# A change to a kernel

A Trainium2 kernel in raw Bass. Each change is traced through the code before it is run; then its result is given, and at the end why.

## The inputs

The reference program's inputs, by name, type and shape:

~~~text
x: float32 [8192, 64]
adj: float32 [8192, 8192]
L0_gnn_u: float32 [8192, 64]
L1_gnn_W: float32 [128, 64]
L1_gnn_b: float32 [64]
L2_gnn_W: float32 [64, 64]
L3_gnn_W: float32 [64, 128]
~~~

## The kernel

This version passes the check below. Parts that the changes do not touch are left out, as marked.

~~~python
from contextlib import ExitStack
import concourse.bass as bass
from concourse import mybir
N = 8192
F = 64
P = 128
TILES = N // P
ROWS = 16
LAST = ROWS - 1
TPR = TILES // ROWS
COLS = TPR * P
FEATS = TPR * F
# ... lines 13 to 15 left out
HEAD = 4
LAYERS = 4
# ... lines 18 to 21 left out
DEFER = [12, 12, 6, 6, 6, 6, 6, 4, 2] + [0] * 7
SINGLES = [list(range(LAST, b, -1)) for b in range(ROWS)]
DEFERRED = [SINGLES[b][:DEFER[b]] for b in range(ROWS)]
FIRST_A = (((3, 1), (1, 1)), ((3, 2), (2, 1)), ((3, 3), (2, 2)))
FIRST_C = (((0, 0), (1, 0)), ((3, 0), (2, 0)))
# ... lines 27 to 31 left out
HEAD_PLACE = {2: upper, 3: lower}
GROUPS_AFTER = {b: [] for b in range(HEAD, ROWS)}
for quad in range(3):
    pending = list(range(4 * quad + 3))
    for b in range(4 * quad + 4, 4 * quad + 8):
        share = -(-len(pending) // (4 * quad + 8 - b))
        GROUPS_AFTER[b] = [(quad, r) for r in pending[:share]]
        pending = pending[share:]
FINAL_ROWS = [0, 1, 14, 13, 12] + list(range(2, 12))
# ... lines 41 to 57 stand in the diff
    BANK_UP[b] = BANK_UP[b + 5]
BANK_DOWN = {3: 0, 1: 3, 2: 2, 0: 4} | {b: (1, 0, 2)[(b - HEAD) % 3] for b in range(HEAD, ROWS)}
GROUP_BANKS = (3, 4)
# ... lines 61 to 75 left out
PLACE = {key: n for n, key in enumerate(RING_LOADS)}
DIAGS = {key: n for n, key in enumerate(key for key in LOADS if key[0] == "diag")}
def units_let_go():
    out = list(RING_LOADS)
    for phase in (2, 3):
        at = PLACE[(phase, *HEAD_PLACE[phase](FIRST_A[0][0]))]
# ... lines 82 to 89 left out
def gnn_stack(nc, x_in, u_in, stream_in, w1_in, b1_in, w2_in, w3_in, x_out):
# ... lines 91 to 95 left out
    with ctx:
        def sbuf(name, shape):
            return ctx.enter_context(nc.sbuf_tensor(name, shape, fp32))
        def psum(name, shape):
            return ctx.enter_context(nc.psum_tensor(name, shape, fp32))
        def sem(name):
            return ctx.enter_context(nc.semaphore(name))
# ... lines 103 to 105 left out
        ring = [sbuf(f"ring{i}", [P, UNIT]) for i in range(RING)]
        diag = [sbuf(f"diag{i}", [P, UNIT]) for i in range(2)]
        y = sbuf("y", [P, ROWS * COLS])
        row_sum = sbuf("row_sum", [P, UNIT])
        row_total = [sbuf(f"row_total{i}", [P, COLS]) for i in range(2)]
# ... lines 111 to 122 stand in the diff
        rooted = sbuf("rooted", [P, TILES // QUARTERS])
        inverse = sbuf("inverse", [P, TILES // QUARTERS])
        deg_to_root = sbuf("deg_to_root", [P, TPR])
# ... lines 126 to 138 stand in the diff
        gp_step = sem("gp_step")
        unit_loaded = [sem(f"unit_loaded{i}") for i in range(RING)]
        diag_loaded = [sem(f"diag_loaded{i}") for i in range(2)]
        unit_freed = sem("unit_freed")
        unit_summed = sem("unit_summed")
        diag_used = sem("diag_used")
        diag_plus_one = sem("diag_plus_one")
        diag_freed = sem("diag_freed")
# ... lines 147 to 154 stand in the diff
        total_ready = sem("total_ready")
        deg_done = sem("deg_done")
# ... lines 157 to 164 stand in the diff
        h_ready = sem("h_ready")
        out_stored = sem("out_stored")
        block = ctx.enter_context(nc.Block())
        def own(buf, b):
            return buf[:, b * FEATS:(b + 1) * FEATS]
        def own_y(b, half=None):
            rows = slice(0, P) if half is None else slice(half * F, (half + 1) * F)
            return y[rows, b * COLS:(b + 1) * COLS]
        def half_of(bank, half):
            return acc[bank][half * F:(half + 1) * F, :]
        def by_tile(ap):
            return ap.rearrange("p (t f) -> p t f", f=F)
        def of_row(buf, b):
            return buf[:, b * TPR:(b + 1) * TPR]
# ... lines 179 to 189 left out
        def freed(key):
            return unit_freed, FREED[key] + 1
        def diag_let_go(phase, b):
# ... lines 193 to 200 stand in the diff
            for q in PROLOGUE:
                part = slice(q * quarter, (q + 1) * quarter)
                sp.dma_start(x[:, part], x_in[:, part]).then_inc(xu_loaded[q], 16)
                sp.dma_start(u[:, part], u_in[:, part]).then_inc(xu_loaded[q], 16)
            for key in LOADS:
# ... lines 206 to 210 left out
                else:
                    n = PLACE[key]
                    if n >= RING:
                        before = RING_LOADS[n - RING]
                        sp.wait_ge(*freed(before))
# ... lines 216 to 219 left out
        @block.gpsimd
        def _(gp):
            nc.gpsimd.memset(own_y(LAST, 1), 0.0).then_inc(gp_step, 1)
# ... lines 223 to 230 stand in the diff
            nc.gpsimd.affine_select(out=below[:, 0, :], in_=below[:, 0, :], compare_op=ALU.not_equal,
                                    fill=1.0, base=0, pattern=[[-1, F]],
                                    channel_multiplier=1).then_inc(gp_step, 1)
            gp.wait_ge(gp_step, 3)
            nc.gpsimd.affine_select(out=below[:, 0, :], in_=below[:, 0, :], compare_op=ALU.not_equal,
                                    fill=1.0, base=-F, pattern=[[-1, F]],
                                    channel_multiplier=1).then_inc(consts_ready, 1)
            gp.wait_ge(z_done, rank(1, LAST) + 1)
            nc.gpsimd.memset(own_y(LAST, 1), 0.0).then_inc(last_zeroed, 1)
            for b in ORDER[3]:
                gp.wait_ge(h_ready, QUARTERS + rank(3, b) + 1)
                gp.dma_start(x_out[:, b * FEATS:(b + 1) * FEATS], own(x, b)).then_inc(out_stored, 16)
# ... lines 243 to 255 stand in the diff
                nonlocal roots
                roots += 1
                act.wait_ge(root_asked, roots)
                nc.scalar.activation(out, in_, ACT.Sqrt).then_inc(root_done, 1)
            def norm_root():
                root(rooted[:, 0:TPR], to_root[:, 0:TPR])
            def degree_root():
                root(deg_rooted[:, :], deg_to_root[:, :])
            def copy_y(b, bank, half):
                nc.scalar.copy(own_y(b, 0), half_of(bank, half)).then_inc(y_copied, 1)
# ... lines 266 to 284 stand in the diff
                if b > 0:
                    norm_root()
                    if not DEFER[b - 1]:
                        degree_root()
                if b == LAST:
                    for r in (14, 13, 12, 11):
                        copy_hT(1, r)
# ... lines 292 to 298 stand in the diff
                    act.wait_ge(*freed((1, b, b - 1)))
                if b < LAST:
                    copy_y_both(b, b % 2, 2 + b % 2)
                else:
                    copy_y(b, b % 2, 0)
# ... lines 304 to 347 stand in the diff
            copy_y(0, BANK_DOWN[0], 0)
            copy_y(1, BANK_DOWN[1], 1)
            act.wait_ge(head_done, 4 + 4)
            copy_y(2, BANK_DOWN[2], 1)
            copy_y(3, BANK_DOWN[3], 0)
# ... lines 353 to 386 stand in the diff
                return nc.tensor.matmul(half_of(bank, half), h[layer % 2][:, J * F:(J + 1) * F], moving,
                                        start=start, stop=stop)
            def await_unit(key, *layers):
                pe.wait_ge(*loaded(key))
                for layer in layers:
                    pe.wait_ge(*state(layer, key[2]))
            def alone(key, layer, low, high, first, last_low, last_high):
                for k in (0, 2):
                    J = key[2] * TPR + k
                    mm(low, 0, layer, J, source_tile(slot(key), k), first and k == 0, last_low and k == 2)
                    done = mm(high, 1, layer, J + 1, source_tile(slot(key), k + 1),
                              first and k == 0, last_high and k == 2)
                done.then_inc(unit_freed, 1)
            def both(key, layer, bank, first, first_next, last, last_next):
                for k in range(TPR):
                    J = key[2] * TPR + k
                    mm(bank, 0, layer, J, source_tile(slot(key), k), first and k == 0, last and k == TPR - 1)
                    done = mm(bank, 1, layer + 1, J, source_tile(slot(key), k),
                              first_next and k == 0, last_next and k == TPR - 1)
                done.then_inc(unit_freed, 1)
# ... lines 407 to 418 stand in the diff
                    pe.wait_ge(z_taken, n)
                for t in range(TPR):
# ... lines 421 to 461 stand in the diff
                    at = (b * TPR + t) * F
                    nc.tensor.matmul(half_of(bank, half)[:, t * P:(t + 1) * P], h[0][:, at:at + F], ident[:, :],
                                     start=False, stop=False)
            def head_first(phase, step, behind=None):
                banks = BANK_UP if phase == 2 else BANK_DOWN
                for k in range(TPR):
                    for half, job in enumerate(step):
                        b, g = HEAD_PLACE[phase](job)
                        key = (phase, b, g)
                        if k == 0:
                            await_unit(key, phase - 1)
                        done = mm(banks[b], half, phase - 1, g * TPR + k, source_tile(slot(key), k),
                                  k == 0 and job[1] == min(job[0], 1), k == TPR - 1 and job[1] == 0)
                        if k == TPR - 1 and job[1] == 0:
                            done.then_inc(head_done, 1)
                    if k == 1 and behind is not None:
                        behind()
            def head_second(phase, step, behind=None):
                banks = BANK_UP if phase == 2 else BANK_DOWN
                for k in range(TPR):
                    for half, job in enumerate(step):
# ... lines 483 to 486 left out
                        done = mm(banks[b], half, phase, g * TPR + k, source_tile(slot(key), k),
                                  k == 0 and job[1] == 0, k == TPR - 1 and job[1] == job[0])
                        if k == TPR - 1:
                            done.then_inc(unit_freed, 1)
                    if k == 1 and behind is not None:
                        behind()
            pe.wait_ge(consts_ready, 1)
# ... lines 494 to 500 stand in the diff
                    if i == 0 and b > 0:
                        finish(0, b - 1)
                        sum_degrees(1, b - 1)
                if b >= 2:
                    pe.wait_ge(part_copied, PARTS.index((1, b - 2)) + 1)
                for g in range(b - 1):
                    await_unit((1, b, g), 0, 1)
                    both((1, b, g), 0, low, b == LAST and g == 0, g == 0, False, False)
# ... lines 509 to 521 stand in the diff
                        mm(low, 0, 0, k, source_tile(diag_slot(1, b), k), False, k == 2)
                        done = mm(high, 1, 0, k + 1, source_tile(diag_slot(1, b), k + 1), False, k == 2)
                    done.then_inc(diag_used, 1)
                else:
                    pe.wait_ge(diag_plus_one, b)
                    pe.wait_ge(*state(1, b - 1))
                    for k in range(TPR):
                        used = mm(low, 0, 0, b * TPR + k, source_tile(diag_slot(1, b), k), False, False)
                        done = mm((b - 1) % 2, 1, 1, (b - 1) * TPR + k, source_tile(diag_slot(1, b - 1), k),
                                  b == 1 and k == 0, k == TPR - 1)
                    used.then_inc(diag_used, 1)
# ... lines 533 to 538 stand in the diff
            head_first(2, FIRST_A[2])
            pe.wait_ge(diag_plus_one, ROWS)
            pe.wait_ge(*state(1, LAST))
            for k in (0, 1):
                J = LAST * TPR + k
                mm(1, 1, 1, J, source_tile(diag_slot(1, LAST), k), False, k == 1)
# ... lines 545 to 551 stand in the diff
            head_second(2, SECOND_D[2], behind=lambda: finish(1, 12))
# ... lines 553 to 572 stand in the diff
            head_first(3, FIRST_A[2])
            add_self(BANK_DOWN[1], 1, 1)
            add_self(BANK_DOWN[3], 0, 3)
            add_self(BANK_DOWN[2], 1, 2)
            head_first(3, FIRST_C[0], behind=lambda: add_self(BANK_DOWN[0], 0, 0))
# ... lines 578 to 581 left out
            head_second(3, SECOND_D[2], behind=lambda: finish(2, 3))
            head_second(3, SECOND_D[3])
            head_second(3, SECOND_D[4])
            unfinished = []
# ... lines 586 to 598 stand in the diff
                    if unfinished:
# ... lines 600 to 609 stand in the diff
                    mm(bank, 0, 2, b * TPR + k, source_tile(diag_slot(3, b), k), False, False)
                    if b > HEAD:
                        done = mm(BANK_DOWN[b - 1], 1, 3, (b - 1) * TPR + k, source_tile(diag_slot(3, b - 1), k),
                                  False, k == TPR - 1)
                if b > HEAD:
                    done.then_inc(diag_freed, 1)
# ... lines 616 to 618 left out
                for quad, r in GROUPS_AFTER[b]:
                    n = GROUPS.index((quad, r))
                    if n < 2:
# ... lines 622 to 628 stand in the diff
                        alone((4, r, g), 3, GROUP_BANKS[n % 2], GROUP_BANKS[n % 2], g == sources[0],
                              g == sources[-1], g == sources[-1])
                        if unfinished:
                            finish(2, unfinished.pop())
# ... lines 633 to 639 stand in the diff
                        mm(bank, 1, 3, J, source_tile(diag_slot(3, LAST), k), False, k == 1)
                        done = mm(bank, 0, 3, J + 2, source_tile(diag_slot(3, LAST), k + 2), k == 0, k == 1)
                    done.then_inc(diag_freed, 1)
                    finish(3, ended.pop())
# ... lines 644 to 660 stand in the diff
            finish(3, ended.pop())
        @block.vector
        def _(dve):
            steps = 0
            roots = 0
            def chain(instruction):
                nonlocal steps
                steps += 1
                instruction.then_inc(dve_step, 1)
                dve.wait_ge(dve_step, steps)
            def spread(ap):
                return ap.unsqueeze(2).to_broadcast([P, ap.shape[1], F])
            def ask_root(out, in_, scale, offset):
                nonlocal roots
                roots += 1
                nc.vector.tensor_scalar(out, in_, scale, offset, ALU.mult, ALU.add).then_inc(root_asked, 1)
            def ask_root_of(out, in_, least):
# ... lines 678 to 684 stand in the diff
                                                     in1=by_tile(xs), op0=ALU.mult, op1=ALU.add))
# ... lines 686 to 691 stand in the diff
                size = TILES * F // QUARTERS
                part = slice(q * size, (q + 1) * size)
                cen, sq = row_sum[:, 0:size], row_sum[:, size:2 * size]
                n = TILES // QUARTERS
# ... lines 696 to 700 left out
                nc.vector.scalar_tensor_tensor(out=h[0][:, part], in0=u[:, part], scalar=P_DROP, in1=h[0][:, part],
                                               op0=ALU.is_ge, op1=ALU.mult).then_inc(h_ready, 1)
            def take_z(layer, b):
                dve.wait_ge(z_done, rank(layer, b) + 1)
                return Z[:, :]
            def z_read(layer, b, instruction):
                n = rank(layer, b)
                instruction.then_inc(z_taken, 1)
                dve.wait_ge(z_taken, n + 1)
            def scaled_z(layer, b, scales):
# ... lines 711 to 719 stand in the diff
                                               scalar=0.0, in1=spread(v), op0=ALU.max,
                                               op1=ALU.mult).then_inc(h_ready, 1)
                dve.wait_ge(*state(layer + 1, b))
            def end_layer_0(b):
# ... lines 724 to 742 stand in the diff
                next_states(2, b)
            def end_layer_3(b):
                scaled_z(3, b, deg_inverse)
                nc.vector.tensor_tensor(own(x, b), z_sb[:, :], own(x, b), ALU.add).then_inc(h_ready, 1)
                dve.wait_ge(h_ready, QUARTERS + rank(3, b) + 1)
            def sum_unit(key, count):
                dve.wait_ge(*loaded(key))
                before = row_sum[:, :] if count > 1 else slot(count_first)[:, :]
                nc.vector.tensor_tensor(row_sum[:, :], before, slot(key)[:, :],
                                        ALU.add).then_inc(unit_summed, 1 if count > 1 else 2)
# ... lines 753 to 756 left out
            def fold(phase, b):
# ... lines 758 to 762 left out
                nc.vector.tensor_tensor(row_total[n % 2][:, :], row_sum[:, 0:COLS], row_sum[:, COLS:2 * COLS],
                                        ALU.add).then_inc(total_ready, 1)
                dve.wait_ge(total_ready, n + 1)
            def add_one(b):
# ... lines 767 to 771 left out
                nc.vector.tensor_tensor(last, last, ident[:, :], ALU.add).then_inc(diag_plus_one, 1)
            def degrees(phase, b):
# ... lines 774 to 776 left out
                if phase == 1:
                    nc.vector.tensor_scalar(deg, DEG, 1.0, None, ALU.add).then_inc(deg_taken, 1)
                else:
                    nc.vector.tensor_tensor(deg, DEG, deg, ALU.add).then_inc(deg_taken, 1)
                dve.wait_ge(deg_taken, n + 1)
                if phase == 1 and DEFER[b]:
# ... lines 783 to 817 stand in the diff
                if b > 0:
                    end_layer_0(b - 1)
                    degrees(1, b - 1)
                units = [(1, b, g) for g in SINGLES[b][DEFER[b]:] + list(range(b))]
                count_first = units[0]
                for i, key in enumerate(units[1:], 1):
                    if i == 1:
                        dve.wait_ge(*loaded(count_first))
# ... lines 826 to 846 stand in the diff
                    dve.wait_ge(*loaded(count_first))
                    for i, key in enumerate(units[1:], 1):
# ... lines 849 to 868 stand in the diff
                fold_group(3, r)
                end_layer_3(r)
# ... lines 871 to 892 left out
~~~

## The check

Each version is built for the chip and then run in the instruction-level simulator with its race detector on. The run must end, and the outputs must be finite and agree with the reference within bounds. A version can fail by a data race, a semaphore race, a deadlock, NaN or inf, wrong values, a read of memory that it has not written, or a refusal by the build. The simulator fills memory that was never written with NaN and refuses most reads of bytes that still belong to an earlier tile.

## Change 1, to the kernel above

~~~diff
--- before.py
+++ after.py
@@ -41,17 +41,16 @@
 GROUPS = [qr for b in range(HEAD, ROWS) for qr in GROUPS_AFTER[b]] + [(3, r) for r in FINAL_ROWS]
 def group_sources(quad, r):
     return [g for g in range(4 * quad, 4 * quad + 4) if g > r]
-def opens_row(quad, r):
-    return quad == (r + 1) // 4
 ORDER = (list(range(ROWS)), list(range(LAST, -1, -1)), list(range(ROWS)),
          [0, 1, 15, 14, 13, 12] + list(range(2, 12)))
 def rank(layer, b):
     return layer * ROWS + ORDER[layer].index(b)
 PARTS = ([(1, b) for b in range(LAST)] + [(2, b) for b in range(LAST - 1, -1, -1)] +
          [(3, b) for b in range(LAST)])
-TOPS_LATE = {4: [0], 5: [1, 2], 6: [3, 4]} | {b: [b - 2] for b in range(7, ROWS)}
-TOPS = ([(1, b) for b in (14, 13, 12, 11, 15, 10, 9, 8, 7, 6, 5, 4, 3, 2, 1, 0)] +
+TURNS_LATE = {4: [0], 5: [1, 2], 6: [3, 4]} | {b: [b - 2] for b in range(7, ROWS)}
+TURNS = ([(1, b) for b in (14, 13, 12, 11, 15, 10, 9, 8, 7, 6, 5, 4, 3, 2, 1, 0)] +
         [(3, b) for b in range(ROWS)])
+TURNS_EARLY = {7: 14, 8: 13, 9: 12, 11: 11}
 DEGREES = [(1, b) for b in range(ROWS)] + [(2, b) for b in range(LAST, -1, -1) if DEFER[b]]
 BANK_UP = {13: 0, 12: 2, 11: 4, 14: 3, 10: 1}
 for b in range(9, -1, -1):
@@ -111,12 +110,10 @@
         z_sb = sbuf("z_sb", [P, FEATS])
         centred = sbuf("centred", [P, FEATS])
         squares = sbuf("squares", [P, FEATS])
-        top_sb = [sbuf(f"top_sb{i}", [P, FEATS]) for i in range(5)]
-        hT = [sbuf(f"hT{i}", [P, 2 * P]) for i in range(2)]
+        scaled = [sbuf(f"scaled{i}", [P, FEATS]) for i in range(2)]
         ident = sbuf("ident", [P, P])
         ones = sbuf("ones", [P, 1])
         below = sbuf("below", [P, LAYERS, F])
-        above = sbuf("above", [P, LAYERS, 2 * F])
         bias = sbuf("bias", [P, F])
         mean = sbuf("mean", [P, TILES // QUARTERS])
         to_root = sbuf("to_root", [P, TILES // QUARTERS])
@@ -126,13 +123,14 @@
         deg_rooted = sbuf("deg_rooted", [P, TPR])
         degree = sbuf("degree", [P, TILES])
         deg_clipped = sbuf("deg_clipped", [P, TILES])
+        deg_clipped_inverse = sbuf("deg_clipped_inverse", [P, TILES])
         deg_inverse = sbuf("deg_inverse", [P, TILES])
         deg_rsqrt = sbuf("deg_rsqrt", [P, TILES])
         acc = [psum(f"acc{i}", [P, COLS]) for i in range(5)]
         Z = psum("Z", [P, FEATS])
-        TOP = psum("TOP", [P, FEATS])
-        HT_DEG = psum("HT_DEG", [P, 2 * P + TPR])
-        HT, DEG = HT_DEG[:, 0:2 * P], HT_DEG[:, 2 * P:2 * P + TPR]
+        HT_bank = psum("HT", [P, 2 * P])
+        DEG_bank = psum("DEG", [P, TPR])
+        HT, DEG = HT_bank[:, :], DEG_bank[:, :]
         xu_loaded = [sem(f"xu_loaded{q}") for q in range(QUARTERS)]
         weights_loaded = sem("weights_loaded")
         consts_ready = sem("consts_ready")
@@ -147,8 +145,8 @@
         head_done = sem("head_done")
         y_copied = sem("y_copied")
         part_copied = sem("part_copied")
-        group_copied = sem("group_copied")
         group_folded = sem("group_folded")
+        last_copied = sem("last_copied")
         last_zeroed = sem("last_zeroed")
         z_done = sem("z_done")
         z_taken = sem("z_taken")
@@ -157,8 +155,8 @@
         deg_taken = sem("deg_taken")
         hT_done = sem("hT_done")
         hT_copied = sem("hT_copied")
-        top_done = sem("top_done")
-        top_taken = sem("top_taken")
+        scaled_ready = sem("scaled_ready")
+        sums_ready = sem("sums_ready")
         root_asked = sem("root_asked")
         root_done = sem("root_done")
         dve_step = sem("dve_step")
@@ -193,8 +191,9 @@
             return diag_freed, DIAGS["diag", phase, b] + 1
         def state(layer, b):
             return h_ready, 1 + PROLOGUE.index(b // TPR) if layer == 0 else QUARTERS + rank(layer - 1, b) + 1
-        def opened(quad, r):
-            return sum(opens_row(*group) for group in GROUPS[:GROUPS.index((quad, r)) + 1])
+        def gathered(layer, b):
+            place = ORDER[layer].index(b) + 1
+            return (sums_ready, place) if layer == 1 else (y_copied, place + layer // 2 * ROWS)
         @block.sync
         def _(sp):
             quarter = TILES * F // QUARTERS
@@ -223,8 +222,7 @@
             gp.wait_ge(gp_step, 1)
             nc.gpsimd.memset(ident[:, :], 0.0)
             nc.gpsimd.memset(ones[:, :], 1.0)
-            nc.gpsimd.memset(below[:, 0, :], 0.0)
-            nc.gpsimd.memset(above[:, :, :], 0.0).then_inc(gp_step, 1)
+            nc.gpsimd.memset(below[:, 0, :], 0.0).then_inc(gp_step, 1)
             gp.wait_ge(gp_step, 2)
             nc.gpsimd.affine_select(out=ident[:, :], in_=ident[:, :], compare_op=ALU.not_equal, fill=1.0,
                                     base=0, pattern=[[-1, P]], channel_multiplier=1)
@@ -243,13 +241,12 @@
             gp.wait_ge(out_stored, 16 * ROWS)
         @block.scalar
         def _(act):
-            act.wait_ge(consts_ready, 1)
-            for half in (slice(0, F), slice(F, 2 * F)):
-                act.dma_start(above[half, 1, half], w1_in[0:F, :]).then_inc(weights_loaded, 16)
-                act.dma_start(above[half, 3, half], w3_in[0:F, :]).then_inc(weights_loaded, 16)
-                act.dma_start(below[half, 1, :], w1_in[F:2 * F, :]).then_inc(weights_loaded, 16)
-                act.dma_start(below[half, 2, :], w2_in).then_inc(weights_loaded, 16)
-                act.dma_start(below[half, 3, :], w3_in[F:2 * F, :]).then_inc(weights_loaded, 16)
+            act.dma_start(below[0:F, 1, :], w1_in[F:2 * F, :]).then_inc(weights_loaded, 16)
+            act.dma_start(below[F:2 * F, 1, :], w1_in[0:F, :]).then_inc(weights_loaded, 16)
+            act.dma_start(below[0:F, 2, :], w2_in).then_inc(weights_loaded, 16)
+            act.dma_start(below[F:2 * F, 2, :], w2_in).then_inc(weights_loaded, 16)
+            act.dma_start(below[0:F, 3, :], w3_in[F:2 * F, :]).then_inc(weights_loaded, 16)
+            act.dma_start(below[F:2 * F, 3, :], w3_in[0:F, :]).then_inc(weights_loaded, 16)
             act.dma_start(bias[:, :], b1_in.to_broadcast([P, F])).then_inc(weights_loaded, 16)
             roots = 0
             def root(out, in_):
@@ -266,19 +263,15 @@
             def copy_y_both(b, low, high):
                 nc.scalar.copy(own_y(b, 0), half_of(low, 0))
                 nc.scalar.copy(own_y(b, 1), half_of(high, 1)).then_inc(y_copied, 1)
-            def copy_part(b, bank, half):
-                nc.scalar.copy(own_y(b, 1), half_of(bank, half)).then_inc(part_copied, 1)
+            def copy_part(layer, b, bank, half):
+                nc.scalar.copy(own_y(b, 1 if layer == 2 else 0), half_of(bank, half)).then_inc(part_copied, 1)
             def copy_hT(layer, b):
-                n = TOPS.index((layer, b))
-                act.wait_ge(hT_done, n + 1)
-                if n >= 2:
-                    act.wait_ge(top_done, n - 1)
-                nc.scalar.copy(hT[n % 2][:, :], HT).then_inc(hT_copied, 1)
-            def copy_group(quad, r):
-                act.wait_ge(*freed((4, r, group_sources(quad, r)[-1])))
-                act.wait_ge(z_done, rank(2, r) + 1)
-                bank = GROUP_BANKS[GROUPS.index((quad, r)) % 2]
-                nc.scalar.copy(own_y(r, 0), half_of(bank, 0)).then_inc(group_copied, 1)
+                act.wait_ge(hT_done, TURNS.index((layer, b)) + 1)
+                by_parity = own_y(b, 1).rearrange("p (k l n) -> p l k n", k=2, l=2)
+                for parity in range(2):
+                    turned = HT[parity * F:(parity + 1) * F, :].rearrange("p (k n) -> p k n", k=2)
+                    done = nc.scalar.copy(by_parity[:, parity], turned)
+                done.then_inc(hT_copied, 1)
             for _ in PROLOGUE:
                 root(rooted[:, :], to_root[:, :])
             for b in range(ROWS):
@@ -292,7 +285,7 @@
                 if b > 0:
                     act.wait_ge(*diag_let_go(1, b - 1))
                     act.wait_ge(z_done, rank(0, b - 1) + 1)
-                    copy_part(b - 1, (b - 1) % 2, 1)
+                    copy_part(1, b - 1, (b - 1) % 2, 1)
                 if b == 0:
                     act.wait_ge(diag_used, 1)
                 else:
@@ -304,44 +297,35 @@
             norm_root()
             degree_root()
             act.wait_ge(*diag_let_go(1, LAST))
-            copy_y_both(15, 1, 1)
-            copy_hT(1, 15)
-            act.wait_ge(head_done, 1)
-            copy_y(14, BANK_UP[14], 0)
-            act.wait_ge(head_done, 2)
-            copy_y(13, BANK_UP[13], 1)
-            norm_root()
-            norm_root()
-            act.wait_ge(head_done, 4)
-            copy_y(12, BANK_UP[12], 1)
-            copy_y(11, BANK_UP[11], 0)
-            norm_root()
-            norm_root()
+            nc.scalar.copy(own_y(LAST, 0), half_of(1, 0)).then_inc(last_copied, 1)
+            copy_hT(1, LAST)
+            for _ in range(4):
+                norm_root()
             act.wait_ge(*freed((2, 14, 15)))
-            copy_part(14, BANK_UP[14], 1)
+            copy_part(2, 14, BANK_UP[14], 1)
             norm_root()
             norm_root()
             act.wait_ge(*freed((2, 13, 14)))
-            copy_part(13, BANK_UP[13], 0)
+            copy_part(2, 13, BANK_UP[13], 0)
             norm_root()
             norm_root()
             act.wait_ge(*freed((2, 12, 13)))
-            copy_part(12, BANK_UP[12], 0)
+            copy_part(2, 12, BANK_UP[12], 0)
             act.wait_ge(*freed((2, 11, 12)))
-            copy_part(11, BANK_UP[11], 1)
+            copy_part(2, 11, BANK_UP[11], 1)
+            norm_root()
+            norm_root()
             for b in range(LAST - 1 - HEAD, -1, -1):
                 if b < LAST - 1 - HEAD:
                     act.wait_ge(z_done, rank(1, b + 1) + 1)
-                    copy_part(b + 1, BANK_UP[b + 1], 1)
-                copy_hT(1, b)
-                norm_root()
-                norm_root()
+                    copy_part(2, b + 1, BANK_UP[b + 1], 1)
+                    norm_root()
+                    norm_root()
                 if DEFER[b]:
                     degree_root()
-                act.wait_ge(*freed((2, b, b + 1)))
-                copy_y(b, BANK_UP[b], 0)
+                copy_hT(1, b)
             act.wait_ge(z_done, rank(1, 0) + 1)
-            copy_part(0, BANK_UP[0], 1)
+            copy_part(2, 0, BANK_UP[0], 1)
             norm_root()
             norm_root()
             act.wait_ge(head_done, 4 + 2)
@@ -353,34 +337,28 @@
             norm_root()
             norm_root()
             act.wait_ge(*freed((3, 0, 0)))
-            copy_part(0, BANK_DOWN[0], 1)
+            copy_part(3, 0, BANK_DOWN[0], 1)
             norm_root()
             act.wait_ge(*freed((3, 1, 1)))
-            copy_part(1, BANK_DOWN[1], 0)
+            copy_part(3, 1, BANK_DOWN[1], 0)
             norm_root()
             act.wait_ge(*freed((3, 2, 2)))
-            copy_part(2, BANK_DOWN[2], 0)
+            copy_part(3, 2, BANK_DOWN[2], 0)
             act.wait_ge(*freed((3, 3, 3)))
-            copy_part(3, BANK_DOWN[3], 1)
+            copy_part(3, 3, BANK_DOWN[3], 1)
             for b in range(HEAD, ROWS):
-                for r in TOPS_LATE[b]:
+                for r in TURNS_LATE[b]:
                     copy_hT(3, r)
                 if b > HEAD:
                     act.wait_ge(*diag_let_go(3, b - 1))
-                    copy_part(b - 1, BANK_DOWN[b - 1], 1)
+                    copy_part(3, b - 1, BANK_DOWN[b - 1], 1)
                 act.wait_ge(*freed((3, b, b - 1)))
                 copy_y(b, BANK_DOWN[b], 0)
                 norm_root()
-                for quad, r in GROUPS_AFTER[b]:
-                    if opens_row(quad, r):
-                        copy_group(quad, r)
             copy_hT(3, 14)
             copy_hT(3, 15)
             act.wait_ge(*diag_let_go(3, LAST))
-            copy_y_both(LAST, BANK_DOWN[LAST], BANK_DOWN[LAST])
-            for r in FINAL_ROWS:
-                if opens_row(3, r):
-                    copy_group(3, r)
+            nc.scalar.copy(own_y(LAST, 0), half_of(BANK_DOWN[LAST], 0)).then_inc(last_copied, 1)
         @block.tensor
         def _(pe):
             def mm(bank, half, layer, J, moving, start, stop):
@@ -407,12 +385,13 @@
             def finish(layer, b):
                 n = rank(layer, b)
                 if layer < 3:
-                    pe.wait_ge(y_copied, n + 1)
+                    pe.wait_ge(*gathered(layer, b))
                 elif b == LAST:
-                    pe.wait_ge(y_copied, 3 * ROWS + 1)
+                    pe.wait_ge(sums_ready, ROWS + 1)
                 else:
                     pe.wait_ge(group_folded, GROUPS.index((3, b)) + 1)
-                    pe.wait_ge(group_copied, opened(3, b))
+                if layer % 2:
+                    pe.wait_ge(hT_copied, TURNS.index((layer, b)) + 1)
                 if layer == 2 and b == LAST:
                     pe.wait_ge(last_zeroed, 1)
                 if n >= 1:
@@ -421,41 +400,24 @@
                     mm_z = nc.tensor.matmul(Z[:, t * F:(t + 1) * F], own_y(b)[:, t * P:(t + 1) * P], below[:, layer, :],
                                             start=True, stop=True)
                 mm_z.then_inc(z_done, 1)
-            turned = summed = 0
             def sum_degrees(phase, b):
-                nonlocal summed
                 n = DEGREES.index((phase, b))
                 pe.wait_ge(total_ready, n + 1)
                 if n >= 1:
                     pe.wait_ge(deg_taken, n)
-                if turned:
-                    pe.wait_ge(hT_copied, turned)
-                summed = n + 1
                 for t in range(TPR):
                     mm_d = nc.tensor.matmul(DEG[:, t:t + 1], row_total[n % 2][:, t * P:(t + 1) * P], ones[:, :],
                                             start=True, stop=True)
                 mm_d.then_inc(deg_done, 1)
             def turn_own(layer, b):
-                nonlocal turned
-                n = TOPS.index((layer, b))
-                pe.wait_ge(*state(layer, b))
+                n = TURNS.index((layer, b))
+                pe.wait_ge(scaled_ready, n + 1)
                 if n >= 1:
                     pe.wait_ge(hT_copied, n)
-                pe.wait_ge(deg_taken, summed)
-                turned = n + 1
                 for k in range(2):
-                    at = b * FEATS + k * P
-                    mm_t = nc.tensor.transpose(HT[:, k * P:(k + 1) * P], h[layer % 2][:, at:at + P], ident[:, :])
+                    columns = slice(k * P, (k + 1) * P)
+                    mm_t = nc.tensor.transpose(HT[:, columns], scaled[n % 2][:, columns], ident[:, :])
                 mm_t.then_inc(hT_done, 1)
-            def top(layer, b):
-                n = TOPS.index((layer, b))
-                pe.wait_ge(hT_copied, n + 1)
-                if n >= 1:
-                    pe.wait_ge(top_taken, n)
-                for k in range(2):
-                    mm_t = nc.tensor.matmul(TOP[:, k * 2 * F:(k + 1) * 2 * F], hT[n % 2][:, k * P:(k + 1) * P],
-                                            above[:, layer, :], start=True, stop=True)
-                mm_t.then_inc(top_done, 1)
             def add_self(bank, half, b):
                 pe.wait_ge(*state(2, b))
                 for t in range(TPR):
@@ -494,7 +456,7 @@
             for b in range(ROWS):
                 low, high = b % 2, 2 + b % 2
                 if b >= 2:
-                    pe.wait_ge(y_copied, rank(0, b - 2) + 1)
+                    pe.wait_ge(*gathered(0, b - 2))
                 for i, g in enumerate(SINGLES[b]):
                     await_unit((1, b, g), 0)
                     alone((1, b, g), 0, low, high, i == 0, False, b > 0 and g == b + 1)
@@ -509,13 +471,8 @@
                     if b == LAST and g == 0:
                         finish(0, b - 1)
                         sum_degrees(1, b - 1)
-                    if b == LAST and 3 <= g <= 10:
-                        if g % 2:
-                            turn_own(1, 14 - (g - 3) // 2)
-                        else:
-                            top(1, 14 - (g - 3) // 2)
-                        if g == 3:
-                            pe.wait_ge(weights_loaded, 11 * 16)
+                    if b == LAST and g in TURNS_EARLY:
+                        turn_own(1, TURNS_EARLY[g])
                 pe.wait_ge(*diag_arrived(1, b))
                 if b == 0:
                     for k in (0, 2):
@@ -533,6 +490,7 @@
                     done.then_inc(diag_freed, 1)
                     await_unit((1, b, b - 1), 0, 1)
                     both((1, b, b - 1), 0, low, False, b == 1, True, False)
+            pe.wait_ge(weights_loaded, 7 * 16)
             pe.wait_ge(part_copied, PARTS.index((1, 14)) + 1)
             head_first(2, FIRST_A[0], behind=lambda: (finish(0, LAST), sum_degrees(1, LAST)))
             head_first(2, FIRST_A[1])
@@ -545,7 +503,7 @@
                 done = mm(1, 0, 1, J + 2, source_tile(diag_slot(1, LAST), k + 2), k == 0, k == 1)
             done.then_inc(diag_freed, 1)
             turn_own(1, LAST)
-            head_first(2, FIRST_C[0], behind=lambda: (top(1, LAST), finish(1, LAST)))
+            head_first(2, FIRST_C[0], behind=lambda: finish(1, LAST))
             head_first(2, FIRST_C[1], behind=lambda: finish(1, 14))
             head_second(2, SECOND_D[0], behind=lambda: finish(1, 13))
             head_second(2, SECOND_D[1])
@@ -553,20 +511,21 @@
             head_second(2, SECOND_D[3], behind=lambda: finish(1, 11))
             head_second(2, SECOND_D[4])
             for b in range(LAST - 1 - HEAD, -1, -1):
-                pe.wait_ge(y_copied, rank(1, b + 5) + 1)
+                pe.wait_ge(*gathered(1, b + 5))
                 if b + 5 < LAST:
                     pe.wait_ge(part_copied, PARTS.index((2, b + 5)) + 1)
-                for g in range(LAST, b, -1):
-                    if g == b + 1 and DEFER[b]:
+                sources = list(range(LAST, b, -1))
+                for i, g in enumerate(sources):
+                    if DEFER[b] and i == min(DEFER[b] + 1, len(sources) - 1):
                         sum_degrees(2, b)
                     await_unit((2, b, g), 1, 2)
                     both((2, b, g), 1, BANK_UP[b], g == LAST, g == LAST, g == b + 1, g == b + 1)
-                    if g == LAST:
-                        if b < LAST - 1 - HEAD:
-                            finish(1, b + 1)
+                    if i == 0 and b < LAST - 1 - HEAD:
+                        finish(1, b + 1)
+                    if i == 0 and not DEFER[b]:
                         turn_own(1, b)
-                    if g == LAST - 1:
-                        top(1, b)
+                if DEFER[b]:
+                    turn_own(1, b)
             pe.wait_ge(part_copied, PARTS.index((2, 1)) + 1)
             head_first(3, FIRST_A[0], behind=lambda: finish(1, 0))
             head_first(3, FIRST_A[1])
@@ -586,13 +545,13 @@
             for b in range(HEAD, ROWS):
                 bank = BANK_DOWN[b]
                 if b == HEAD:
-                    pe.wait_ge(y_copied, rank(1, 0) + 1)
+                    pe.wait_ge(*gathered(1, 0))
                     pe.wait_ge(part_copied, PARTS.index((2, 0)) + 1)
                 else:
                     held = {5: 3, 6: 2}.get(b, b - 3)
-                    pe.wait_ge(y_copied, rank(2, held) + 1)
+                    pe.wait_ge(*gathered(2, held))
                     pe.wait_ge(part_copied, PARTS.index((3, held)) + 1)
-                tops = TOPS_LATE[b]
+                turns = TURNS_LATE[b]
                 for i, g in enumerate(range(b - 1)):
                     await_unit((3, b, g), 2, 3)
                     both((3, b, g), 2, bank, i == 0, i == 0, False, False)
@@ -600,10 +559,8 @@
                         finish(2, unfinished.pop())
                     if i == 0:
                         add_self(bank, 0, b)
-                    if i % 2 == 0 and i // 2 < len(tops):
-                        turn_own(3, tops[i // 2])
-                    if i % 2 == 1 and i // 2 < len(tops):
-                        top(3, tops[i // 2])
+                    if i < len(turns):
+                        turn_own(3, turns[i])
                 pe.wait_ge(*diag_arrived(3, b))
                 pe.wait_ge(*state(3, b - 1))
                 for k in range(TPR):
@@ -622,7 +579,6 @@
                         pe.wait_ge(part_copied, PARTS.index((3, 1)) + 1)
                     else:
                         pe.wait_ge(group_folded, n - 1)
-                        pe.wait_ge(group_copied, opened(*GROUPS[n - 2]))
                     sources = group_sources(quad, r)
                     for g in sources:
                         await_unit((4, r, g), 3)
@@ -633,7 +589,7 @@
             ended = []
             for place, r in enumerate(FINAL_ROWS):
                 if place == 2:
-                    pe.wait_ge(y_copied, rank(2, LAST) + 1)
+                    pe.wait_ge(*gathered(2, LAST))
                     bank = BANK_DOWN[LAST]
                     for k in (0, 1):
                         J = LAST * TPR + k
@@ -644,17 +600,14 @@
                     ended.append(LAST)
                 n = GROUPS.index((3, r))
                 pe.wait_ge(group_folded, n - 1)
-                pe.wait_ge(group_copied, opened(*GROUPS[n - 2]))
                 sources = group_sources(3, r)
                 for i, g in enumerate(sources):
                     await_unit((4, r, g), 3)
                     alone((4, r, g), 3, GROUP_BANKS[n % 2], GROUP_BANKS[n % 2], i == 0,
                           g == sources[-1], g == sources[-1])
                     if place < 2:
-                        if i == 0:
+                        if i == 1:
                             turn_own(3, 14 + place)
-                        if i == 1:
-                            top(3, 14 + place)
                     if ended:
                         finish(3, ended.pop())
                 ended.append(r)
@@ -678,7 +631,7 @@
                 nonlocal roots
                 roots += 1
                 nc.vector.tensor_scalar(out, in_, least, None, ALU.max).then_inc(root_asked, 1)
-            def layer_norm(xs, cen, sq, n):
+            def layer_norm(xs, cen, sq, n, meanwhile=None):
                 m, v = mean[:, 0:n], inverse[:, 0:n]
                 chain(nc.vector.tensor_reduce(m, by_tile(xs), X, ALU.add))
                 chain(nc.vector.scalar_tensor_tensor(out=by_tile(cen), in0=spread(m), scalar=-1.0 / F,
@@ -686,6 +639,8 @@
                 chain(nc.vector.tensor_tensor(sq, cen, cen, ALU.mult))
                 chain(nc.vector.tensor_reduce(v, by_tile(sq), X, ALU.add))
                 ask_root(to_root[:, 0:n], v, 1.0 / F, LN_EPS)
+                if meanwhile is not None:
+                    meanwhile()
                 dve.wait_ge(root_done, roots)
                 chain(nc.vector.reciprocal(v, rooted[:, 0:n]))
             def prologue(q):
@@ -711,9 +666,9 @@
                 z = take_z(layer, b)
                 z_read(layer, b, nc.vector.tensor_tensor(by_tile(z_sb[:, :]), by_tile(z), spread(of_row(scales, b)),
                                                          ALU.mult))
-            def next_states(layer, b, scale=None):
+            def next_states(layer, b, scale=None, meanwhile=None):
                 xs, v = own(x, b), inverse[:, 0:TPR]
-                layer_norm(xs, centred[:, :], squares[:, :], TPR)
+                layer_norm(xs, centred[:, :], squares[:, :], TPR, meanwhile)
                 if scale is not None:
                     chain(nc.vector.tensor_tensor(v, v, scale, ALU.mult))
                 nc.vector.scalar_tensor_tensor(out=by_tile(own(h[(layer + 1) % 2], b)), in0=by_tile(centred[:, :]),
@@ -724,19 +679,36 @@
                 z = take_z(0, b)
                 z_read(0, b, nc.vector.tensor_tensor(own(x, b), z, own(x, b), ALU.add))
                 next_states(0, b)
-            def end_layer_1(b):
-                scaled_z(1, b, deg_clipped)
-                chain(nc.vector.tensor_tensor(z_sb[:, :], z_sb[:, :], top_sb[b % 5][:, :], ALU.add))
+            def gather_1(b):
+                if b == LAST:
+                    dve.wait_ge(*diag_let_go(1, LAST))
+                    dve.wait_ge(last_copied, 1)
+                    fresh, put_by = half_of(1, 1), own_y(b, 0)
+                elif b > LAST - 1 - HEAD:
+                    dve.wait_ge(head_done, {14: 1, 13: 2, 12: 3, 11: 4}[b])
+                    dve.wait_ge(part_copied, PARTS.index((1, b)) + 1)
+                    fresh, put_by = half_of(BANK_UP[b], {14: 0, 13: 1, 12: 1, 11: 0}[b]), own_y(b, 0)
+                else:
+                    dve.wait_ge(*freed((2, b, b + 1)))
+                    dve.wait_ge(part_copied, PARTS.index((1, b)) + 1)
+                    fresh, put_by = half_of(BANK_UP[b], 0), own_y(b, 0)
+                nc.vector.tensor_tensor(own_y(b, 0), fresh, put_by, ALU.add).then_inc(sums_ready, 1)
+            def end_layer_1(b, meanwhile=None, meanwhile_again=None):
+                scaled_z(1, b, deg_clipped_inverse)
+                chain(nc.vector.tensor_tensor(by_tile(z_sb[:, :]), by_tile(z_sb[:, :]),
+                                              bias[:, :].unsqueeze(1).to_broadcast([P, TPR, F]), ALU.add))
                 chain(nc.vector.scalar_tensor_tensor(out=squares[:, :], in0=z_sb[:, :], scalar=0.0, in1=z_sb[:, :],
                                                      op0=ALU.max, op1=ALU.mult))
                 chain(nc.vector.tensor_reduce(mean[:, 0:TPR], by_tile(squares[:, :]), X, ALU.add))
                 ask_root_of(to_root[:, 0:TPR], mean[:, 0:TPR], L2_EPS ** 2)
+                if meanwhile is not None:
+                    meanwhile()
                 dve.wait_ge(root_done, roots)
                 chain(nc.vector.reciprocal(inverse[:, 0:TPR], rooted[:, 0:TPR]))
                 chain(nc.vector.scalar_tensor_tensor(out=by_tile(z_sb[:, :]), in0=by_tile(z_sb[:, :]), scalar=0.0,
                                                      in1=spread(inverse[:, 0:TPR]), op0=ALU.max, op1=ALU.mult))
                 chain(nc.vector.tensor_tensor(own(x, b), z_sb[:, :], own(x, b), ALU.add))
-                next_states(1, b, scale=of_row(deg_rsqrt, b))
+                next_states(1, b, scale=of_row(deg_rsqrt, b), meanwhile=meanwhile_again)
             def end_layer_2(b):
                 scaled_z(2, b, deg_rsqrt)
                 chain(nc.vector.tensor_tensor(own(x, b), z_sb[:, :], own(x, b), ALU.add))
@@ -783,35 +755,34 @@
                     return
                 ask_root_of(deg_to_root[:, :], deg, LEAST_DEGREE)
                 chain(nc.vector.tensor_scalar(of_row(deg_clipped, b), deg, 1.0, None, ALU.max))
-                chain(nc.vector.reciprocal(of_row(deg_clipped, b), of_row(deg_clipped, b)))
+                chain(nc.vector.reciprocal(of_row(deg_clipped_inverse, b), of_row(deg_clipped, b)))
                 chain(nc.vector.reciprocal(of_row(deg_inverse, b), deg))
                 dve.wait_ge(root_done, roots)
                 rsq = of_row(deg_rsqrt, b)
                 chain(nc.vector.reciprocal(rsq, deg_rooted[:, :]))
                 chain(nc.vector.scalar_tensor_tensor(out=rsq, in0=deg, scalar=0.0, in1=rsq, op0=ALU.is_gt,
                                                      op1=ALU.mult))
-            def take_top(layer, b):
-                n = TOPS.index((layer, b))
-                dve.wait_ge(top_done, n + 1)
-                if layer == 1:
-                    nc.vector.tensor_tensor(by_tile(top_sb[b % 5][:, :]), by_tile(TOP[:, :]),
-                                            bias[:, :].unsqueeze(1).to_broadcast([P, TPR, F]),
-                                            ALU.add).then_inc(top_taken, 1)
-                else:
-                    nc.vector.tensor_tensor(own(x, b), TOP[:, :], own(x, b), ALU.add).then_inc(top_taken, 1)
-                dve.wait_ge(top_taken, n + 1)
+            def scale_own(layer, b):
+                n = TURNS.index((layer, b))
+                if n >= 2:
+                    dve.wait_ge(hT_done, n - 1)
+                nc.vector.tensor_tensor(by_tile(scaled[n % 2][:, :]), by_tile(own(h[layer % 2], b)),
+                                        spread(of_row(deg_clipped if layer == 1 else degree, b)),
+                                        ALU.mult).then_inc(scaled_ready, 1)
             def fold_group(quad, r):
                 n = GROUPS.index((quad, r))
                 dve.wait_ge(*freed((4, r, group_sources(quad, r)[-1])))
                 dve.wait_ge(part_copied, PARTS.index((3, r)) + 1)
                 bank = GROUP_BANKS[n % 2]
-                if opens_row(quad, r):
-                    nc.vector.tensor_tensor(own_y(r, 1), half_of(bank, 1), own_y(r, 1),
-                                            ALU.add).then_inc(group_folded, 1)
-                else:
-                    dve.wait_ge(group_copied, opened((r + 1) // 4, r))
-                    nc.vector.tensor_tensor(own_y(r), acc[bank][:, :], own_y(r), ALU.add).then_inc(group_folded, 1)
+                chain(nc.vector.tensor_tensor(own_y(r, 0), half_of(bank, 0), own_y(r, 0), ALU.add))
+                nc.vector.tensor_tensor(own_y(r, 0), half_of(bank, 1), own_y(r, 0), ALU.add).then_inc(group_folded, 1)
                 dve.wait_ge(group_folded, n + 1)
+            def gather_last():
+                dve.wait_ge(*diag_let_go(3, LAST))
+                bank = BANK_DOWN[LAST]
+                dve.wait_ge(last_copied, 2)
+                nc.vector.tensor_tensor(own_y(LAST, 0), half_of(bank, 1), own_y(LAST, 0),
+                                        ALU.add).then_inc(sums_ready, 1)
             for q in PROLOGUE:
                 prologue(q)
             for b in range(ROWS):
@@ -826,21 +797,26 @@
                     if i == len(units) - 1 and i > 1:
                         sum_diag(b)
                     sum_unit(key, i)
-                    if b == LAST and i in (5, 7, 9, 11):
-                        take_top(1, 14 - (i - 5) // 2)
+                    if b == LAST and i in (3, 5, 7, 9):
+                        scale_own(1, 14 - (i - 3) // 2)
                     if i == 1 and len(units) == 2:
                         sum_diag(b)
                 fold(1, b)
                 add_one(b)
             end_layer_0(LAST)
             degrees(1, LAST)
-            take_top(1, LAST)
-            for b in range(LAST, LAST - 1 - HEAD, -1):
+            dve.wait_ge(weights_loaded, 7 * 16)
+            scale_own(1, LAST)
+            gather_1(15)
+            end_layer_1(15, lambda: gather_1(14), lambda: gather_1(13))
+            end_layer_1(14, lambda: gather_1(12), lambda: gather_1(11))
+            for b in (13, 12, 11):
                 end_layer_1(b)
             for b in range(LAST - 1 - HEAD, -1, -1):
+                if not DEFER[b]:
+                    scale_own(1, b)
                 if b < LAST - 1 - HEAD:
                     end_layer_1(b + 1)
-                take_top(1, b)
                 if DEFER[b]:
                     units = [(2, b, g) for g in DEFERRED[b]]
                     count_first = units[0]
@@ -849,20 +825,23 @@
                         sum_unit(key, i)
                     fold(2, b)
                     degrees(2, b)
+                    scale_own(1, b)
+                gather_1(b)
             end_layer_1(0)
             for b in range(HEAD):
                 end_layer_2(b)
+            scale_own(3, 0)
             for b in range(HEAD, ROWS):
-                for r in TOPS_LATE[b]:
-                    take_top(3, r)
+                for r in TURNS_LATE[b + 1] if b < LAST else [14]:
+                    scale_own(3, r)
                 end_layer_2(b)
                 for quad, r in GROUPS_AFTER[b]:
                     fold_group(quad, r)
-            take_top(3, 14)
+            scale_own(3, LAST)
             fold_group(3, 0)
-            take_top(3, 15)
             end_layer_3(0)
             fold_group(3, 1)
+            gather_last()
             end_layer_3(1)
             end_layer_3(LAST)
             for r in FINAL_ROWS[2:]:
~~~

### Trace

**Step 1. Inventory, in diff order.**
- `opens_row` goes. `TOPS` becomes `TURNS`, and `TURNS_EARLY = {7: 14, 8: 13, 9: 12, 11: 11}` is new.
- SBUF: `top_sb`, `hT`, `above` go; `scaled[2]`, `deg_clipped_inverse` come.
- PSUM: `TOP` and `HT_DEG` become `HT` and `DEG`.
- Semaphores: `group_copied`, `top_*` go; `last_copied`, `scaled_ready`, `sums_ready` come.
- `gathered` replaces `opened`; gpsimd loses the `above` memset.
- ACT: six weight DMAs into `below` plus bias. `copy_part` takes a layer, and `copy_hT` writes `own_y(b, 1)`. The layer-1 `copy_y` calls go and the roots are regrouped.
- PE: `finish`, `sum_degrees`, `turn_own` change; `top` goes.
- DVE: `meanwhile` hooks, `gather_1`, `scale_own`, `gather_last`; `fold_group` now folds into half 0.

**Step 2. PSUM and weights.** Five `acc` tensors fill five banks (512 fp32 each). Z, HT and DEG replace Z, TOP and HT_DEG, so there are still eight tensors. The DMAs fill all 128 partitions of `below` for layers 1, 2 and 3. Layer 0 stays with gpsimd, at a disjoint column block, so dropping ACT's `consts_ready` wait leaves no overlap. There are seven DMAs, and `weights_loaded` is awaited at `7 * 16` by PE before phase 2 and by DVE before the bias is used. The full total means all have landed.

**Step 3. Algebra of the folded top product.** Does Z equal the former sum? `below[F:2F, 1]` is `w1_in[0:F]`, and the upper half of y holds own features times `deg_clipped`. `scaled_z(1, b, deg_clipped_inverse)` divides that back out. Layer 3 multiplies by `degree` and divides through `deg_inverse`. In `copy_hT`, HT partition l*64+f, column k*128+n is tile 2k+l. `"p (k l n) -> p l k n"` indexed at `parity` writes that tile's columns. The values agree.

**Step 4. `copy_hT` overwriting y.** `own_y(14, 1)` was read by `finish(0, 14)`. DVE takes that Z in `end_layer_0(14)`, then runs `scale_own(1, 14)` (`scaled_ready` 1), PE transposes at g = 7 (`hT_done` 1), and ACT copies. The chain orders the overwrite. Row 15 has the same chain through `end_layer_0(LAST)`, and gpsimd's second memset waits for `z_done` of (1, 15). `scaled` reuse: n = 2 waits for `hT_done` 1 and n = 3 for 2, which are the transposes of slots 0 and 1.

**Step 5. Operands of the gathers.** `nc.vector.tensor_tensor(own_y(b, 0), fresh, put_by, ALU.add)` takes one PSUM input, sometimes at partition 64, and one SBUF input at partition 0. The Trainium skill's Vector page objects to two SBUF tensor inputs starting in different quadrants; here there is only one SBUF input, and only one PSUM input, so neither limit is touched.

**Step 6. `sums_ready` order.** DVE runs `gather_1` for 15, 14, 13, 12, 11, 10 … 0, which is `ORDER[1]`, so place 1 is row 15 and place 16 is row 0. `gather_last` makes it 17, and `finish(3, LAST)` waits for `ROWS + 1` = 17. `y_copied` counts 16 for layer 0 and 16 for layer 2, and `place + layer // 2 * ROWS` matches.

**Step 7. Does `gather_1` wait for the right head matmuls?** The new waits are `dve.wait_ge(head_done, {14: 1, 13: 2, 12: 3, 11: 4}[b])`. The increments come from `head_first`: for each `half, job in enumerate(step)`, at `k == TPR - 1 and job[1] == 0`, `done.then_inc(head_done, 1)`. Only `FIRST_C = (((0, 0), (1, 0)), ((3, 0), (2, 0)))` has `job[1] == 0`.

`upper` is left out, but the printed halves pin down its rows. Job 3 runs from (3, 3) to (3, 0), so it has four sources, as row 11 has (15 to 12). It sits in half 0, and `gather_1` reads row 11 from half 0. Job 2 has three steps in half 1: row 12, read from half 1. Jobs 0 and 1 are rows 14 and 13.

So `FIRST_C[0]` at k = 3 gives row 14 → 1 and row 13 → 2. `FIRST_C[1]` at k = 3 issues half 0 first: row 11 → 3. Then comes half 1: row 12 → 4. The table has rows 12 and 11 exchanged. The removed ACT code waited for `head_done` 4 before both copies.

**Step 8. Is row 12 ordered by anything else?** `gather_1(12)` reads `half_of(BANK_UP[12], 1)`, which is bank 2, partitions 64–127. The writer still outstanding when `head_done` is 3 is the k = 3, half 1 matmul into that same bank and half.

- The `part_copied` wait is for index of (1, 12) + 1 = 13, an ACT copy from layer 1's first part. It says nothing of this matmul.
- The gather runs as `meanwhile` in `end_layer_1(14, ...)`, after `take_z(1, 14)`. `finish(1, 14)` is the `behind` of `head_first(2, FIRST_C[1])` and runs at k == 1, so its `z_done` precedes the k = 2 and k = 3 matmuls.
- The `root_done` wait of that row comes after `meanwhile()`. Earlier roots belong to row 15, and ACT has no `head_done` wait left before its four `norm_root` calls.

Nothing orders the read after the last matmul. DVE does several chained operations first, so the values may well be complete in time, but no semaphore makes them so. PSUM's page also warns that a TensorE write beside a VectorE read in one bank and quadrant is a collision.

**Step 9. Rows 14, 13 and 11.** Row 14 waits 1, row 13 waits 2, and each is its own increment. Row 11 waits 4, which is past its increment 3. These close.

**Step 10. Could a deadlock come earlier?** `finish(1, LAST)` at k = 1 of `FIRST_C[0]` needs `sums_ready` 1 and `hT_copied` 5. Both come from row 15's diagonal and `turn_own(1, LAST)`, issued before. `gather_1(14)` and `gather_1(13)` need that step to end, and `finish(1, LAST)` does not need them. `finish(1, 14)` needs `sums_ready` 2, given inside `end_layer_1(15)`. For b = 10, `scale_own` precedes `turn_own`, and `gather_1(10)` follows the last unit. For b = 8 (deferred), `degrees` precedes `scale_own`, and `turn_own` stands after the units. No cycle appears.

**Step 11. Late turns.** `scale_own(3, r)` follows `end_layer_2(r)`: row 0 after the head rows, then [1, 2], [3, 4], then r = b − 1 up to 13, after which rows 14 and 15 follow. `(3, 2)` has n = 18 and waits for `hT_done` 17, the transpose of row 0 at b = 4, which PE reaches. `fold_group` chains its two adds into half 0, and `finish(3, r)` waits for `group_folded` and `hT_copied`.

**Step 12. Weighing.** The one fault found is the swapped threshold: row 12's PSUM half can be read while its closing matmul is still unordered. It holds on every schedule as a missing order, whatever the timing, so the race detector should report it first. Wrong values or a collision would need unlucky timing. The forecast is a data race on bank 2 between PE and DVE. The residual doubt is `upper`, which is not printed.

Verdict before the run: it fails with a data race (chance of passing: 8 in 100).

### Result

The version failed with a data race.

~~~text
PsumBankConflict: PSUM bank conflict (core 0): DVE READ(acc2) and the earlier PE WRITE(acc2) both use PSUM bank 2, partitions 64-95, and nothing orders them: the earlier instruction is PE instruction #1754 and engine DVE is only synchronized with PE instructions through #1753.
Prior Instruction I-4593 :  PE Matmult out=[dt.float32@acc2_set+32768:[[512, 64], [1, 512]]] in=[dt.float32@ring9_set+1536:[[2048, 128], [1, 512]], dt.float32@h1_set+4032:[[4096, 128], [1, 64]]] start_tensor_calc=False stop_tensor_calc=True tile_size=(128, 64) tile_position=(0, 64)  update:S[head_done]++1
Current Instruction I-9949 : DVE TensorTensor wait:S[part_copied]>=13 out=[dt.float32@y_set+6144:[[8192, 64], [1, 512]]] in=[dt.float32@acc2_set+32768:[[512, 64], [1, 512]], dt.float32@y_set+6144:[[8192, 64], [1, 512]]] op=AluOpType.add  update:S[sums_ready]++1
~~~

## Trying a fix

Steps 7 and 8 found this fault. PE #1754, the half 1 matmul into acc2 with head_done++1, is row 12's last and makes the fourth increment; gather_1(12) waits for three, so DVE is synchronized only through #1753, row 11's. Rows 12 and 11 need each other's thresholds.

~~~diff
--- before.py
+++ after.py
@@ -686,5 +686,5 @@
                     fresh, put_by = half_of(1, 1), own_y(b, 0)
                 elif b > LAST - 1 - HEAD:
-                    dve.wait_ge(head_done, {14: 1, 13: 2, 12: 3, 11: 4}[b])
+                    dve.wait_ge(head_done, {14: 1, 13: 2, 11: 3, 12: 4}[b])
                     dve.wait_ge(part_copied, PARTS.index((1, b)) + 1)
                     fresh, put_by = half_of(BANK_UP[b], {14: 0, 13: 1, 12: 1, 11: 0}[b]), own_y(b, 0)
~~~

Row 12 now waits for the fourth increment, carried by its own closing matmul; row 11 waits for the third, its own, and is gathered later anyway. PE reaches the fourth increment after finish(1, 14), which needs only sums_ready 2, given earlier on DVE, so no cycle arises. The remaining risk is a second fault that the first one hid in the late turns, the scaled buffers or the group folds, none of which has yet been reached by a clean run. Chance of passing: 85 in 100.

The patched version passed the check.

The pass shows that the exchanged thresholds remove the race; it was not run on a chip. The patch cures the fault, adds no surplus order and gives up no overlap or part of the change. The forecast says `finish(1, 14)` "needs only sums_ready 2"; it also waits for `hT_copied` 1 and for `z_taken`. Both come without `gather_1(12)`, so the conclusion about a cycle stands.

## Why change 1 failed

The deciding rule comes from the code: a semaphore value does not cover the increments after it in PE order. The removed ACT code waited for `head_done` 4 before it copied either row, so the order of the two halves did not matter there.

A chip would be exposed too: the PSUM page says a TensorE write beside a VectorE read of one bank and quadrant is not arbitrated, raises an error and can return wrong data. Whether the two accesses overlap on hardware was not run.

The trace in hindsight. The forecast of the trace was right. Steps 7 and 8 decided it, and the message confirms the bank, the half and the missing order.

Step 7 misstates one order in "Job 3 runs from (3, 3) to (3, 0)": the printed order is (3, 1), (3, 2), (3, 3), (3, 0). The count of four sources stands, and the conclusion does not change.

Step 7 also inferred the rows, because `upper` is left out; the `acc2` pair settles row 12. The pass of the patched version agrees with the closures in steps 2 to 6 and 9 to 11, as far as the simulator goes. The trace named no second fault, and none appeared.

To carry over. When the reader of a shared completion count moves to per-item thresholds, write out the increments in the producer's issue order, down to the order of the halves in one step, and check that each threshold reaches at least its own item's last increment. A higher one, such as the 4 that row 11 had, is still correct where no cycle arises, but waits for more than it needs.
